# A change to a kernel

A Trainium2 kernel in Tile for eight cores. Each change is traced through the code before it is run; then its result is given, and at the end why.

## The inputs

From the reference program:

~~~python
kernel_name = 'mk_adj_resnorm_d2_adj_r2_12ec9a'
~~~

The reference program's inputs, by name, type and shape, before any split over the cores:

~~~text
x: bfloat16 [4096, 128]
adj: bfloat16 [4096, 4096]
L0_gnn_gcn_w: bfloat16 [128, 128]
L0_gnn_gcn_b: bfloat16 [128]
L0_gnn_ln_g: bfloat16 [128]
L0_gnn_ln_b: bfloat16 [128]
L0_gnn_w_in: bfloat16 [128, 512]
L0_gnn_conv_w: bfloat16 [256, 4]
L0_gnn_conv_b: bfloat16 [256]
L0_gnn_w_xp: bfloat16 [256, 40]
L0_gnn_w_dt: bfloat16 [8, 256]
L0_gnn_b_dt: bfloat16 [256]
L0_gnn_A_log: bfloat16 [256, 16]
L0_gnn_D_skip: bfloat16 [256]
L0_gnn_w_out: bfloat16 [256, 128]
L1_gnn_x2: bfloat16 [4096, 128]
L1_gnn_eps1: bfloat16 [1]
L1_gnn_eps2: bfloat16 [1]
L1_gnn_W1: bfloat16 [3, 128, 128]
L1_gnn_b1: bfloat16 [3, 128]
L1_gnn_W2: bfloat16 [3, 128, 128]
L1_gnn_b2: bfloat16 [3, 128]
L1_gnn_Wm: bfloat16 [128, 256]
L1_gnn_bm: bfloat16 [128]
~~~

## The kernel

This version passes the check below. Lines that stand in the diff are not repeated here, as marked.

~~~python
import numpy as np
from concourse import bass, mybir
dt = mybir.dt
BF, F32 = dt.bfloat16, dt.float32
ACT = mybir.ActivationFunctionType
OP = mybir.AluOpType
G = [list(range(8))]
# ... lines 8 to 13 stand in the diff
    ins = {n: t[tuple(slice(None) for _ in t.shape)] for n, t in ins.items()}
    V, S, P, T, Y = nc.vector, nc.scalar, nc.gpsimd, nc.tensor, nc.sync
    tabn = np.ones((8, 128, 1), np.float32)
    tabn[0] = 0.0
    table = nc.inline_tensor(tabn)
    with (
        tc.sbuf_pool(name="cst", bufs=1) as cst,
        tc.sbuf_pool(name="big", bufs=1) as big,
        tc.sbuf_pool(name="rot", bufs=2) as rot,
        tc.psum_pool(name="pw", bufs=3) as pw,
        tc.psum_pool(name="pe", bufs=2) as pe,
        tc.psum_pool(name="pb", bufs=2) as pb_,
        tc.psum_pool(name="py", bufs=1) as py_,
    ):
        def psw(shape=(128, 512), dtype=F32):
            return pw.tile(list(shape), dtype, tag="w", name="w")
        def rt_(shape, dtype, tag, bufs=2):
            return rot.tile(list(shape), dtype, tag=tag, name=tag, bufs=bufs)
        rcv = [big.tile([128, 8, 96], BF, name=f"rcv{k}") for k in range(NCH)]
        yr = [big.tile([128, 8, 32], BF, name=f"yr{k}") for k in range(NCH)]
        x1all = [big.tile([128, 8, 128], BF, name=f"x1all{k}") for k in range(NCH)]
        fin = [big.tile([128, 8, 256], BF, name=f"fin{i}") for i in range(2)]
        shared = [t[:] for t in rcv + yr + x1all + fin]
        with tc.collective(replica_groups=G, shared_outs=shared, sems=14) as cc:
            sem = list(cc.sems)
            def send(o, i, rearrange=None, repeat=None):
                s = sem.pop()
                inc = cc.remote_dma_broadcast_einops(o, i, remote_sem=s, rearrange=rearrange, repeat=repeat)
                cc.wait_inc(s, inc, acquire=[o])
            S.preload_act_table_set("natural_log_exp_and_others")
            ones = cst.tile([128, 128], BF, name="ones")
            V.memset(ones[:], 1.0)
            ident = cst.tile([128, 128], BF, name="ident")
            P.affine_select(out=ident[:], in_=ones[:], pattern=[[1, 128]], compare_op=OP.is_equal,
                            fill=0.0, base=0, channel_multiplier=-1)
            pid = Y.partition_id()
            pidg = P.partition_id()
            adjv = ins["adj"].rearrange("(k r) j -> k r j", k=NCH)
            adjr = [big.tile([128, 4096], BF, name=f"adjr{k}") for k in range(NCH)]
            adjh = big.tile([12, 4096], BF, name="adjh")
            x_sb = big.tile([128, 32, 128], BF, name="x_sb")
            x2_sb = big.tile([128, 32, 128], BF, name="x2_sb")
            Y.dma_start(out=adjr[0][:], in_=ins["adj"][bass.ds(pid * 128, 128), :])
            for k in range(NCH):
                Y.dma_start(out=adjh[3 * k:3 * k + 3, :], in_=ins["adj"][bass.ds((pid * 128 + (1024 * k + 4093) % 4096) % 4096, 3), :])
            xv = ins["x"].rearrange("(b p) d -> p b d", p=128)
            for i in range(2):
                Y.dma_start(out=x_sb[:, 16 * i:16 * i + 16, :], in_=xv[:, 16 * i:16 * i + 16, :])
            def ld(name, shape, src, eng, dtype=BF, **kw):
                t = cst.tile(list(shape), dtype, name=name)
                eng.dma_start(out=t[:], in_=src, **kw)
                return t
            row = lambda n: ins[n].rearrange("(o k) -> o k", o=1)
            col = lambda n: ins[n].rearrange("(p o) -> p o", o=1)
            pv = cst.tile([128, 16], BF, name="pv")
            gcn_w = ld("gcn_w", [128, 128], ins["L0_gnn_gcn_w"][:, :], S)
            w_in = ld("w_in", [128, 512], ins["L0_gnn_w_in"][:, :], S)
            P.dma_start(out=pv[:, 0:1], in_=col("L0_gnn_gcn_b"))
            P.dma_start(out=pv[:, 1:2], in_=col("L0_gnn_ln_g"))
            P.dma_start(out=pv[:, 2:3], in_=col("L0_gnn_ln_b"))
            convwb = ld("convwb", [128, 256, 4], ins["L0_gnn_conv_w"].partition_broadcast(128), P)
            w_xp = ld("w_xp", [128, 2, 40], ins["L0_gnn_w_xp"].rearrange("(h p) k -> p h k", p=128), P)
            w_dt = ld("w_dt", [8, 256], ins["L0_gnn_w_dt"][:, :], P)
            mk = ld("mk", [128, 1], table[bass.ds(pidg, 1), :, :].rearrange("o p k -> (o p) k"), P, dtype=F32)
            alog = ld("alog", [32, 16], ins["L0_gnn_A_log"].rearrange("(s c) n -> s c n", s=8)[bass.ds(pidg, 1), :, :].rearrange("o c n -> (o c) n"), P)
            convb = ld("convb", [1, 256], row("L0_gnn_conv_b"), P)
            brow = cst.tile([1, 288], BF, name="brow")
            V.memset(brow[:, 256:288], 0.0)
            P.dma_start(out=brow[:, 0:256], in_=row("L0_gnn_b_dt"))
            for k in range(1, NCH):
                Y.dma_start(out=adjr[k][:], in_=ins["adj"][bass.ds(pid * 128 + 1024 * k, 128), :])
            Dbc = ld("Dbc", [128, 256], ins["L0_gnn_D_skip"].partition_broadcast(128), Y)
            w_out = ld("w_out", [128, 2, 128], ins["L0_gnn_w_out"].rearrange("(h p) k -> p h k", p=128), Y)
            xown = ld("xown", [128, NCH, 128], ins["x"].rearrange("(k r) d -> k r d", k=NCH)[:, bass.ds(pid * 128, 128), :].rearrange("k p d -> p k d"), Y)
            bmb = ld("bmb", [128, 128], ins["L1_gnn_bm"].partition_broadcast(128), Y)
            W1 = ld("W1", [128, 3, 128], ins["L1_gnn_W1"].rearrange("l e d -> e l d"), Y)
            W2 = ld("W2", [128, 3, 128], ins["L1_gnn_W2"].rearrange("l e d -> e l d"), Y)
            Wm = ld("Wm", [128, 256], ins["L1_gnn_Wm"][:, :], Y)
            pv2 = cst.tile([128, 8], BF, name="pv2")
            for i in range(3):
                Y.dma_start(out=pv2[:, 2 + i:3 + i], in_=ins["L1_gnn_b1"][i, :].rearrange("(p o) -> p o", o=1))
                Y.dma_start(out=pv2[:, 5 + i:6 + i], in_=ins["L1_gnn_b2"][i, :].rearrange("(p o) -> p o", o=1))
            Y.dma_start(out=pv2[:, 0:1], in_=ins["L1_gnn_eps1"].partition_broadcast(128))
            Y.dma_start(out=pv2[:, 1:2], in_=ins["L1_gnn_eps2"].partition_broadcast(128))
            cen = cst.tile([128, 128], BF, name="cen")
            V.tensor_scalar(out=cen[:], in0=ident[:], scalar1=-1.0 / 128, scalar2=None, op0=OP.add)
            onesm = cst.tile([128, 128], BF, name="onesm")
            V.memset(onesm[:], 1.0 / 128)
            onef = cst.tile([128, 1], F32, name="onef")
            V.memset(onef[:], 1.0)
            epsb = cst.tile([128, 1], F32, name="epsb")
            V.memset(epsb[:], 1e-5)
            sel0 = cst.tile([128, 8], BF, name="sel0")
            sel = cst.tile([128, 8], BF, name="sel")
            P.affine_select(out=sel0[:], in_=ones[:, 0:8], pattern=[[-16, 8]], compare_op=OP.is_ge,
                            fill=0.0, base=0, channel_multiplier=1)
            P.affine_select(out=sel[:], in_=sel0[:], pattern=[[16, 8]], compare_op=OP.is_ge,
                            fill=0.0, base=15, channel_multiplier=-1)
            pvf = cst.tile([128, 3], F32, name="pvf")
            V.tensor_copy(out=pvf[:], in_=pv[:, 0:3])
            wc = cst.tile([128, 4, 256], BF, name="wc")
            for k in range(4):
                V.tensor_tensor(out=wc[:, k, :], in0=w_in[:, 0:256], in1=convwb[:, :, k], op=OP.mult)
            negA = cst.tile([32, 16], F32, name="negA")
            S.activation(out=negA[:], in_=alog[:], func=ACT.Exp)
            V.tensor_scalar(out=negA[:], in0=negA[:], scalar1=-1.0, scalar2=None, op0=OP.mult)
            selA = cst.tile([32, 4, 8, 16], BF, name="selA")
            P.affine_select(out=selA[:].rearrange("p g c n -> p (g c) n"), in_=negA[:].unsqueeze(1).to_broadcast([32, 32, 16]),
                            pattern=[[-1, 32], [0, 16]], compare_op=OP.is_equal, fill=0.0, base=0, channel_multiplier=1)
            selC = cst.tile([96, 8, 16], BF, name="selC")
            P.affine_select(out=selC[:], in_=ones[0:96, :].rearrange("p (c n) -> p c n", c=8), pattern=[[0, 8], [-1, 16]],
                            compare_op=OP.is_equal, fill=0.0, base=-80, channel_multiplier=1)
            W288 = cst.tile([128, 2, 288], BF, name="W288")
            wxT = cst.tile([8, 2, 128], BF, name="wxT")
            ps = psw([8, 2, 128], BF)
            for h in range(2):
                T.transpose(ps[:, h, :], w_xp[:, h, 0:8], ident[:])
            V.tensor_copy(out=wxT[:], in_=ps[:])
            ps = psw([128, 2, 256])
            for h in range(2):
                T.matmul(ps[:, h, :], lhsT=wxT[:, h, :], rhs=w_dt[:], start=True, stop=True)
            V.tensor_copy(out=W288[:, :, 0:256], in_=ps[:])
            V.tensor_copy(out=W288[:, :, 256:288], in_=w_xp[:, :, 8:40])
            adjT = big.tile([128, 32, NCH, 132], BF, name="adjT")
            uT = [big.tile([128, 256], BF, name=f"uT{k}") for k in range(NCH)]
            duT = [big.tile([128, 256], BF, name=f"duT{k}") for k in range(NCH)]
# ... lines 140 to 195 stand in the diff
                             stop=False, skip_group_check=True)
                for h in range(2):
                    for j in range(4):
# ... lines 199 to 381 stand in the diff
~~~

## The check

Each version is built for the chip and then run in the instruction-level simulator with its race detector on. The run must end, and the outputs must be finite and agree with the reference within bounds. A version can fail by a data race, a semaphore race, a deadlock, NaN or inf, wrong values, a read of memory that it has not written, or a refusal by the build. The simulator fills memory that was never written with NaN and refuses most reads of bytes that still belong to an earlier tile. Tile gives a tile its slot at its first write; tiles of one tag take their slots in the order in which the code first writes them, while other ready work may be reordered; a deadlock over slots is found when the kernel is built. The race detector takes semaphore waits and drains, with what follows from them, as order. Queue order serves between TensorE's matmuls and transposes, except in the row-tile case below; on another engine it does not order a compute instruction's write after an earlier compute instruction's read, whatever the distance. It also counts as data races, when nothing orders them, two engines on one PSUM bank and 32-partition quadrant, reads included; two matmuls from different row tiles of one tiling mode into one bank and quadrant; and two Pool instructions in which different Q7 cores both read or both write the same 16 partitions, the cores being counted from each operand's start partition. A wait on an engine's compute instruction covers its earlier compute instructions. Most reads of SBUF or PSUM bytes last written under another tensor's name are refused, padding included.

## Change 1, to the kernel above

~~~diff
--- before.py
+++ after.py
@@ -8,6 +8,85 @@
 NCH = 4
 def input_shard_spec():
     return {}
+class Plan:
+    def __init__(self, res, lat=0.17):
+        self.free = {"PE": 0.0, "ACT": 0.0, "DVE": 0.0, "POOL": 0.0}
+        self.tok = {}
+        self.res = {n: [0.0] * c for n, c in res.items()}
+        self.lat = lat
+        self.streams = []
+    def add(self, prio, gen, start=0.0):
+        st = {"p": prio, "g": gen, "t": start, "e": None}
+        st["n"] = next(gen, None)
+        if st["n"] is not None:
+            self.streams.append(st)
+    def est(self, st):
+        o = st["n"]
+        t = 0.0
+        for d in o.get("deps", ()):
+            if d not in self.tok:
+                return None
+            a, e = self.tok[d]
+            t = max(t, a, )
+        best = None
+        for r in o.get("acq", ()):
+            if not self.res[r]:
+                return None
+            t = max(t, self.res[r][0])
+        for i, (e, c) in enumerate(o["eng"]):
+            s = t
+            if o.get("chain", True):
+                s = max(s, st["t"] + (self.lat if st["e"] not in (None, e) else 0.0))
+            s = max(s, self.free[e])
+            f = s + c + o.get("pen", (0,) * 4)[i]
+            if best is None or f < best[0]:
+                best = (f, s, e, c)
+        return best
+    def run(self):
+        while self.streams:
+            cand = []
+            for st in self.streams:
+                b = self.est(st)
+                if b is not None:
+                    cand.append((b, st))
+            assert cand, [(st["n"], st["p"]) for st in self.streams]
+            s0 = min(b[1] for b, _ in cand)
+            e0 = next(b[2] for b, _ in cand if b[1] == s0)
+            b, st = min(((b, st) for b, st in cand if b[2] == e0 and b[1] <= s0 + 0.15),
+                        key=lambda x: (x[1]["p"], x[0][1]))
+            _, s, e, c = b
+            o = st["n"]
+            f = s + c
+            self.free[e] = f
+            st["t"], st["e"] = f, e
+            for r in o.get("acq", ()):
+                self.res[r].pop(0)
+            for r in o.get("rel", ()):
+                self.res[r].append(f + self.lat)
+                self.res[r].sort()
+            for t, extra in o.get("out", ()):
+                self.tok[t] = (f + self.lat + extra, e)
+            try:
+                st["n"] = st["g"].send(e)
+            except StopIteration:
+                self.streams.remove(st)
+def op(eng, cost=None, deps=(), out=(), acq=(), rel=(), chain=True, pen=None):
+    if isinstance(eng, str):
+        eng = [(eng, cost)]
+    if isinstance(out, str):
+        out = [(out, 0.0)]
+    one = lambda v: (v,) if isinstance(v, str) else tuple(v)
+    d = {"eng": eng, "deps": one(deps), "out": [(o, 0.0) if isinstance(o, str) else o for o in out],
+         "acq": one(acq), "rel": one(rel), "chain": chain}
+    if pen:
+        d["pen"] = pen
+    return d
+def mm(cols):
+    return max(0.03, cols * 0.00060)
+def ac(n, ptr=0, sb=0):
+    return 0.051 + n / 1200 + 0.042 * sb + 0.093 * ptr
+def dv(n, rate=1, ptr=0):
+    return (62 + n / rate) / 960 + 0.06 * ptr
 def kernel(tc, ins, outs):
     nc = tc.nc
     out = outs[0][:, :]
@@ -140,56 +219,86 @@
             szT = [big.tile([128, 256], BF, name=f"szT{k}") for k in range(NCH)]
             res = [big.tile([128, 128], F32, name=f"res{k}") for k in range(NCH)]
             hTs = [big.tile([128, 131], BF, name=f"hT{k}") for k in range(NCH)]
+            def both(o, i, e):
+                if e == "DVE":
+                    V.tensor_copy(out=o, in_=i)
+                else:
+                    S.activation(out=o, in_=i, func=ACT.Copy)
+            EV = lambda n: [("ACT", ac(n)), ("DVE", dv(n))]
             def transposes(k):
-                for g in range(4):
-                    ps = psw([128, 8, 128], BF)
-                    for j in range(8):
-                        b = g * 8 + j
-                        T.transpose(ps[:, j, :], adjr[k][:, b * 128:(b + 1) * 128], ident[:])
-                    dst = adjT[:, g * 8:(g + 1) * 8, k, 4:132]
-                    if k == 0 and g % 2 == 0:
-                        V.tensor_copy(out=dst, in_=ps[:])
-                    else:
-                        S.activation(out=dst, in_=ps[:], func=ACT.Copy)
+                ps = {}
+                def tp():
+                    for g in range(4):
+                        yield op("PE", mm(1024), deps=f"adj{k}", acq="w", out=f"tp{k}{g}", chain=False)
+                        ps[g] = psw([128, 8, 128], BF)
+                        for j in range(8):
+                            b = g * 8 + j
+                            T.transpose(ps[g][:, j, :], adjr[k][:, b * 128:(b + 1) * 128], ident[:])
+                def ev():
+                    for g in range(4):
+                        e = yield op(EV(1024), deps=f"tp{k}{g}", rel="w", out=f"adjT{k}", chain=False, pen=(0, 0.0 if k == 0 else 1.5))
+                        both(adjT[:, g * 8:(g + 1) * 8, k, 4:132], ps[g][:], e)
+                return tp(), ev()
             def halos():
+                yield op("PE", 1.3, deps="halo", acq="w")
                 ps = psw([128, 32, 12], BF)
                 for b in range(32):
                     T.transpose(ps[:, b, :], adjh[:, b * 128:(b + 1) * 128], ident[0:12, 0:12])
+                yield op("DVE", dv(384), rel="w", out="halos")
                 V.tensor_copy(out=adjT[:, :, :, 1:4], in_=ps[:].rearrange("p b (k r) -> p b k r", k=NCH))
-            def silu(ps, o):
+            def silu(ps, o, deps=(), rel=(), out=()):
+                yield op("DVE", dv(256), deps=deps, rel=rel)
                 vc = rt_([128, 256], F32, "vc")
                 V.tensor_scalar(out=vc[:], in0=ps, scalar1=-40.0, scalar2=None, op0=OP.max)
+                yield op("ACT", 3 * ac(256, sb=1) + 0.2)
                 e = rt_([128, 256], F32, "ve")
                 S.activation(out=e[:], in_=vc[:], func=ACT.Exp, scale=-1.0)
                 S.activation(out=e[:], in_=e[:], func=ACT.Ln, bias=onef[:])
                 S.activation(out=e[:], in_=e[:], func=ACT.Exp, scale=-1.0)
+                yield op("DVE", dv(256), out=out)
                 V.tensor_tensor(out=o, in0=vc[:], in1=e[:], op=OP.mult)
             def front(k):
                 n = 131
+                yield op("PE", mm(16 * n), deps=["xa", f"adjT{k}", "halos"], acq="w")
                 pa = psw()
-                for b in range(32):
-                    T.matmul(pa[:, 0:n], lhsT=x_sb[:, b, :], rhs=adjT[:, b, k, 1:132], start=(b == 0), stop=(b == 31))
+                for b in range(16):
+                    T.matmul(pa[:, 0:n], lhsT=x_sb[:, b, :], rhs=adjT[:, b, k, 1:132], start=(b == 0), stop=False)
+                yield op("PE", mm(16 * n), deps="xb")
+                for b in range(16, 32):
+                    T.matmul(pa[:, 0:n], lhsT=x_sb[:, b, :], rhs=adjT[:, b, k, 1:132], start=False, stop=(b == 31))
+                e = yield op(EV(n), rel="w", pen=(0.1, 0))
                 axs = rt_([128, 131], BF, "axs")
-                V.tensor_copy(out=axs[:], in_=pa[:, 0:n])
+                both(axs[:], pa[:, 0:n], e)
+                yield op("PE", mm(n), acq="w")
                 p2 = psw()
                 T.matmul(p2[:, 0:n], lhsT=gcn_w[:], rhs=axs[:], start=True, stop=True)
+                e = yield op([("ACT", ac(n, 1)), ("DVE", dv(n, 1, 1))], rel="w", pen=(0.1, 0))
                 hr = rt_([128, 131], BF, "hr")
-                V.tensor_scalar(out=hr[:], in0=p2[:, 0:n], scalar1=pvf[:, 0:1], scalar2=0.0, op0=OP.add, op1=OP.max)
+                if e == "DVE":
+                    V.tensor_scalar(out=hr[:], in0=p2[:, 0:n], scalar1=pvf[:, 0:1], scalar2=0.0, op0=OP.add, op1=OP.max)
+                else:
+                    S.activation(out=hr[:], in_=p2[:, 0:n], func=ACT.Relu, bias=pvf[:, 0:1])
+                yield op("PE", mm(n), acq="w")
                 p3 = psw()
                 T.matmul(p3[:, 0:n], lhsT=cen[:], rhs=hr[:], start=True, stop=True)
+                yield op("ACT", ac(n))
                 sq = rt_([128, 131], BF, "sq")
                 S.activation(out=sq[:], in_=p3[:, 0:n], func=ACT.Square)
+                yield op("PE", mm(n), acq="w")
                 p4 = psw()
                 T.matmul(p4[:, 0:n], lhsT=onesm[:], rhs=sq[:], start=True, stop=True)
+                yield op("ACT", 2 * ac(n, sb=1) + 0.1, rel="w")
                 rs = rt_([128, 131], F32, "rs")
                 S.activation(out=rs[:], in_=p4[:, 0:n], func=ACT.Ln, bias=epsb[:])
                 S.activation(out=rs[:], in_=rs[:], func=ACT.Exp, scale=-0.5)
+                yield op("DVE", dv(n, 1, 1) + dv(n, 4, 1) + (0.13 if k == 0 else 0), rel="w", out=f"hT{k}")
                 hn = rt_([128, 131], BF, "hn")
                 V.scalar_tensor_tensor(out=hn[:], in0=p3[:, 0:n], scalar=pvf[:, 1:2], in1=rs[:], op0=OP.mult, op1=OP.mult)
                 hT = hTs[k]
                 V.tensor_scalar(out=hT[:], in0=hn[:], scalar1=pvf[:, 2:3], scalar2=None, op0=OP.add)
                 if k == 0:
                     V.tensor_scalar(out=hT[:, 0:3], in0=hT[:, 0:3], scalar1=mk[:], scalar2=None, op0=OP.mult)
+                yield op("PE", mm(1300), acq="w")
                 px = psw([128, 2, 128])
                 for h in range(2):
                     T.matmul(px[:, h, :], lhsT=convb[:, h * 128:(h + 1) * 128], rhs=ones[0:1, :], start=(h == 0),
@@ -199,183 +308,288 @@
                         T.matmul(px[:, h, :], lhsT=wc[:, j, h * 128:(h + 1) * 128], rhs=hT[:, j:j + 128],
                                  start=False, stop=(j == 3), skip_group_check=True)
                 u = rt_([128, 2, 128], BF, "u")
-                silu(px[:].rearrange("p h t -> p (h t)"), u[:].rearrange("p h t -> p (h t)"))
+                yield from silu(px[:].rearrange("p h t -> p (h t)"), u[:].rearrange("p h t -> p (h t)"), rel="w")
+                yield op("PE", mm(900), acq="w")
                 pt = psw()
                 T.matmul(pt[:, 0:288], lhsT=ones[0:1, :], rhs=brow[:], start=True, stop=False)
                 for h in range(2):
                     T.matmul(pt[:, 0:288], lhsT=u[:, h, :], rhs=W288[:, h, :], start=False, stop=(h == 1))
+                snd = rt_([128, 8, 96], BF, "snd")
+                e = rt_([128, 256], F32, "se")
+                yield op("DVE", dv(256))
+                V.tensor_scalar(out=e[:], in0=pt[:, 0:256], scalar1=40.0, scalar2=None, op0=OP.min)
+                yield op("PE", mm(256), acq="w")
                 pu = psw([128, 2, 128], BF)
                 for h in range(2):
                     T.transpose(pu[:, h, :], u[:, h, :], ident[:])
-                snd = rt_([128, 8, 96], BF, "snd")
-                e = rt_([128, 256], F32, "se")
-                V.tensor_scalar(out=e[:], in0=pt[:, 0:256], scalar1=40.0, scalar2=None, op0=OP.min)
-                S.activation(out=uT[k][:], in_=pu[:].rearrange("p h t -> p (h t)"), func=ACT.Copy)
+                yield op("ACT", 2 * ac(256, sb=1) + 0.1)
                 S.activation(out=e[:], in_=e[:], func=ACT.Exp)
                 S.activation(out=e[:], in_=e[:], func=ACT.Ln, bias=onef[:])
+                yield op("ACT", ac(256), rel="w", out=f"uT{k}")
+                S.activation(out=uT[k][:], in_=pu[:].rearrange("p h t -> p (h t)"), func=ACT.Copy)
+                yield op("DVE", dv(256), chain=False)
                 V.tensor_copy(out=snd[:, :, 64:96], in_=pt[:, 256:288].unsqueeze(1).to_broadcast([128, 8, 32]))
                 r8 = lambda ap: ap.rearrange("p (s c) -> p s c", s=8)
+                yield op("DVE", dv(256) + dv(256, 2), deps=f"uT{k}", rel="w")
                 V.tensor_tensor(out=snd[:, :, 0:32], in0=r8(pt[:, 0:256]), in1=r8(e[:]), op=OP.max)
                 V.tensor_tensor(out=snd[:, :, 32:64], in0=snd[:, :, 0:32], in1=r8(uT[k][:]), op=OP.mult)
+                yield op("POOL", 0.06, out=[(f"rcv{k}", 1.6)])
                 send(rcv[k][:], snd[:], rearrange="R p S f -> S p R f")
             def zbranch(k):
+                yield op("PE", mm(256), deps=f"hT{k}", acq="w")
                 pz = psw()
                 T.matmul(pz[:, 0:256], lhsT=hTs[k][:, 3:131], rhs=w_in[:, 256:512], start=True, stop=True)
-                silu(pz[:, 0:256], szT[k][:])
+                yield from silu(pz[:, 0:256], szT[k][:], rel="w")
+                yield op([("DVE", dv(256, 2)), ("POOL", 0.55)], deps=f"uT{k}", out=f"z{k}", pen=(0.5, 0))
                 V.tensor_tensor(out=duT[k][:], in0=uT[k][:], in1=Dbc[:], op=OP.mult)
             hl = [None] * 4
             pyt = py_.tile([128, 2, 8, 32], F32, name="pyt")
-            pc = [0]
+            NU = 8
             def scan(k):
+                rT, Cr, dA, pbt, hst, hct = {}, {}, {}, {}, {}, {}
+                ys = rt_([128, 8, 32], BF, "ys")
                 py = pyt[:, k % 2, :, :]
-                ys = rt_([128, 8, 32], BF, "ys")
-                for q in range(2):
-                    rs = slice(4 * q, 4 * q + 4)
-                    pr = psw([96, 4, 128], BF)
-                    for r in range(4):
-                        T.transpose(pr[:, r, :], rcv[k][:, 4 * q + r, :], ident[:])
-                    rT = rt_([96, 512], BF, "rT")
-                    S.activation(out=rT[:], in_=pr[:].rearrange("p r t -> p (r t)"), func=ACT.Copy)
-                    pC = pe.tile([128, 512], F32, tag="e", name="e")
-                    T.matmul(pC[:], lhsT=selC[64:96].rearrange("p c n -> p (c n)"), rhs=rT[64:96, :], start=True, stop=True)
-                    Cr = rt_([128, 4, 128], BF, "Cr")
-                    S.activation(out=Cr[:].rearrange("p r t -> p (r t)"), in_=pC[:], func=ACT.Copy)
-                    for g in range(4):
-                        pd = pe.tile([128, 512], F32, tag="e", name="e")
-                        T.matmul(pd[:], lhsT=selA[:, g, :, :].rearrange("p c n -> p (c n)"), rhs=rT[0:32, :], start=True, stop=True)
-                        dA = rt_([128, 512], F32, "dA", 4)
-                        S.activation(out=dA[:], in_=pd[:], func=ACT.Exp)
-                        bT = rt_([128, 4, 8, 16], BF, "bT", 4)
-                        P.tensor_tensor(out=bT[:], in0=rcv[k][:, rs, 32 + 8 * g:40 + 8 * g].unsqueeze(3).to_broadcast([128, 4, 8, 16]),
-                                        in1=rcv[k][:, rs, 64:80].unsqueeze(2).to_broadcast([128, 4, 8, 16]), op=OP.mult)
-                        pb = pb_.tile([128, 4, 128], F32, tag="b", name="b")
+                def prep():
+                    for q in range(2):
+                        yield op("PE", mm(512), deps=f"rcv{k}", acq=["w", "rT"])
+                        pr = psw([96, 4, 128], BF)
                         for r in range(4):
-                            T.matmul(pb[:, r, :], lhsT=bT[:, r, :, :].rearrange("p c n -> p (c n)"), rhs=ident[:], start=True, stop=True)
-                        hs = rt_([128, 4, 128], BF, "hs", 4)
-                        V.tensor_tensor_scan(out=hs[:].rearrange("p r t -> p (r t)"), data0=dA[:],
-                                             data1=pb[:].rearrange("p r t -> p (r t)"),
-                                             initial=(0.0 if hl[g] is None else hl[g][:]), op0=OP.mult, op1=OP.add)
-                        if not (k == NCH - 1 and q == 1):
-                            hl[g] = rt_([128, 1], F32, f"hl{g}")
-                            S.activation(out=hl[g][:], in_=hs[:, 3, 127:128], func=ACT.Copy)
-                        hc = rt_([128, 4, 128], BF, "hc", 4)
-                        pc[0] += 1
-                        eng = P if pc[0] % 2 and not (k == NCH - 1 and q == 1) else V
-                        eng.tensor_tensor(out=hc[:], in0=hs[:], in1=Cr[:], op=OP.mult)
-                        for r in range(4):
-                            T.matmul(py[:, 4 * q + r, 8 * g:8 * g + 8], lhsT=hc[:, r, :], rhs=sel[:], start=True, stop=True)
-                    S.activation(out=ys[:, rs, :], in_=py[:, rs, :], func=ACT.Copy)
-                send(yr[k][:], ys[:], rearrange="R p S f -> S p R f")
-            def lnorm(s, o, k):
+                            T.transpose(pr[:, r, :], rcv[k][:, 4 * q + r, :], ident[:])
+                        e = yield op(EV(512), rel="w", pen=(0, 0.4))
+                        rT[q] = rt_([96, 512], BF, "rT")
+                        both(rT[q][:], pr[:].rearrange("p r t -> p (r t)"), e)
+                        for g in range(4):
+                            if g == 1:
+                                yield op("PE", mm(512), acq="e")
+                                pC = pe.tile([128, 512], F32, tag="e", name="e")
+                                T.matmul(pC[:], lhsT=selC[64:96].rearrange("p c n -> p (c n)"), rhs=rT[q][64:96, :], start=True, stop=True)
+                                e = yield op(EV(512), acq="Cr", rel="e", out=f"Cr{k}{q}", pen=(0, 0.4))
+                                Cr[q] = rt_([128, 4, 128], BF, "Cr")
+                                both(Cr[q][:].rearrange("p r t -> p (r t)"), pC[:], e)
+                            yield op("PE", mm(512), acq="e", rel=("rT" if g == 3 else ()))
+                            pd = pe.tile([128, 512], F32, tag="e", name="e")
+                            T.matmul(pd[:], lhsT=selA[:, g, :, :].rearrange("p c n -> p (c n)"), rhs=rT[q][0:32, :], start=True, stop=True)
+                            yield op("ACT", ac(512), acq="dA", rel="e", out=f"dA{k}{q}{g}")
+                            dA[q, g] = rt_([128, 512], F32, "dA", 5)
+                            S.activation(out=dA[q, g][:], in_=pd[:], func=ACT.Exp)
+                def bprod():
+                    for q in range(2):
+                        rs = slice(4 * q, 4 * q + 4)
+                        for g in range(4):
+                            e = yield op([("POOL", 1.0), ("DVE", 0.6)], deps=f"rcv{k}", acq="bT", out=f"bT{k}{q}{g}", chain=False, pen=(0, 1.0))
+                            bT = rt_([128, 4, 8, 16], BF, "bT", 5)
+                            (P if e == "POOL" else V).tensor_tensor(
+                                out=bT[:], in0=rcv[k][:, rs, 32 + 8 * g:40 + 8 * g].unsqueeze(3).to_broadcast([128, 4, 8, 16]),
+                                in1=rcv[k][:, rs, 64:80].unsqueeze(2).to_broadcast([128, 4, 8, 16]), op=OP.mult)
+                            pbt[q, g, 0] = bT
+                def bmm():
+                    for q in range(2):
+                        for g in range(4):
+                            yield op("PE", mm(512), deps=f"bT{k}{q}{g}", acq="b", rel="bT", out=f"pb{k}{q}{g}", chain=False)
+                            pb = pb_.tile([128, 4, 128], F32, tag="b", name="b")
+                            for r in range(4):
+                                T.matmul(pb[:, r, :], lhsT=pbt[q, g, 0][:, r, :, :].rearrange("p c n -> p (c n)"), rhs=ident[:],
+                                         start=True, stop=True)
+                            pbt[q, g] = pb
+                def scans():
+                    for q in range(2):
+                        for g in range(4):
+                            yield op("DVE", 1.15, deps=[f"dA{k}{q}{g}", f"pb{k}{q}{g}"] + ([f"hl{g}{2 * k + q - 1}"] if 2 * k + q else []),
+                                     acq="hs", rel=["b", "dA"], out=f"hs{k}{q}{g}", chain=False)
+                            hs = rt_([128, 4, 128], BF, "hs", 5)
+                            hst[q, g] = hs
+                            V.tensor_tensor_scan(out=hs[:].rearrange("p r t -> p (r t)"), data0=dA[q, g][:],
+                                                 data1=pbt[q, g][:].rearrange("p r t -> p (r t)"),
+                                                 initial=(0.0 if hl[g] is None else hl[g][:]), op0=OP.mult, op1=OP.add)
+                def hls():
+                    for q in range(2):
+                        for g in range(4):
+                            if not (k == NCH - 1 and q == 1):
+                                yield op("ACT", 0.1, deps=f"hs{k}{q}{g}", out=f"hl{g}{2 * k + q}", chain=False)
+                                hl[g] = rt_([128, 1], F32, f"hl{g}")
+                                S.activation(out=hl[g][:], in_=hst[q, g][:, 3, 127:128], func=ACT.Copy)
+                def outs_():
+                    for q in range(2):
+                        rs = slice(4 * q, 4 * q + 4)
+                        for g in range(4):
+                            last = k == NCH - 1 and q == 1
+                            e = yield op([("POOL", 1.11), ("DVE", 0.335)], deps=[f"hs{k}{q}{g}", f"Cr{k}{q}"], acq="hc",
+                                         rel=["hs"] + (["Cr"] if g == 3 else []), pen=(0, 0.0 if last else 1.5), chain=False)
+                            hc = rt_([128, 4, 128], BF, "hc", 5)
+                            (P if e == "POOL" else V).tensor_tensor(out=hc[:], in0=hst[q, g][:], in1=Cr[q][:], op=OP.mult)
+                            yield op("PE", 0.12, rel="hc")
+                            for r in range(4):
+                                T.matmul(py[:, 4 * q + r, 8 * g:8 * g + 8], lhsT=hc[:, r, :], rhs=sel[:], start=True, stop=True)
+                        e = yield op(EV(128))
+                        both(ys[:, rs, :], py[:, rs, :], e)
+                    yield op("POOL", 0.06, out=[(f"yr{k}", 1.4)])
+                    send(yr[k][:], ys[:], rearrange="R p S f -> S p R f")
+                return prep(), bprod(), bmm(), scans(), hls(), outs_()
+            def lnorm(s, o):
+                yield op("DVE", 0.45)
                 st = rt_([128, 6], F32, "st")
                 mv = rt_([128, 2], F32, "mv")
                 rt = rt_([128, 1], F32, "rt")
                 V.bn_stats(out=st[:], in_=s)
                 V.bn_aggr(out=mv[:], in_=st[:])
+                yield op("ACT", 0.4)
                 S.activation(out=rt[:], in_=mv[:, 1:2], func=ACT.Ln, bias=epsb[:])
                 S.activation(out=rt[:], in_=rt[:], func=ACT.Exp, scale=-0.5)
+                yield op("DVE", dv(128, 2, 2))
                 V.tensor_scalar(out=o, in0=s, scalar1=mv[:, 0:1], scalar2=rt[:], op0=OP.subtract, op1=OP.mult)
                 return mv, rt
             def gate(k):
+                yield op("DVE", 2 * dv(256, 2), deps=[f"yr{k}", f"z{k}"])
                 yg = rt_([128, 256], BF, "yg")
                 V.tensor_tensor(out=yg[:], in0=yr[k][:].rearrange("p s c -> p (s c)"), in1=duT[k][:], op=OP.add)
                 V.tensor_tensor(out=yg[:], in0=yg[:], in1=szT[k][:], op=OP.mult)
+                yield op("PE", mm(256), acq="w")
                 pg = psw([128, 2, 128], BF)
                 for h in range(2):
                     T.transpose(pg[:, h, :], yg[:, h * 128:(h + 1) * 128], ident[:])
+                e = yield op(EV(256), rel="w")
                 ygd = rt_([128, 2, 128], BF, "ygd")
-                V.tensor_copy(out=ygd[:], in_=pg[:])
+                both(ygd[:], pg[:], e)
+                yield op("PE", mm(256), acq="w")
                 po = psw()
                 for h in range(2):
                     T.matmul(po[:, 0:128], lhsT=ygd[:, h, :], rhs=w_out[:, h, :], start=(h == 0), stop=(h == 1))
+                yield op("DVE", dv(128), rel="w")
                 s1 = rt_([128, 128], F32, "s1")
                 V.tensor_tensor(out=s1[:], in0=po[:, 0:128], in1=xown[:, k, :], op=OP.add)
                 x1 = rt_([128, 128], BF, "x1")
-                mv, rt = lnorm(s1[:], x1[:], k)
+                mv, rt = yield from lnorm(s1[:], x1[:])
+                yield op("POOL", 0.06, out=[(f"x1{k}", 2.0)])
                 send(x1all[k][:], x1[:], repeat="R p f -> S p R f")
+                yield op("POOL", 0.7, out=f"res{k}")
                 P.tensor_scalar(out=res[k][:], in0=s1[:], scalar1=mv[:, 0:1], scalar2=rt[:], op0=OP.subtract, op1=OP.mult)
                 P.tensor_tensor(out=res[k][:], in0=res[k][:], in1=bmb[:], op=OP.add)
             WT = cst.tile([128, 8, 128], BF, name="WT")
             pvf2 = cst.tile([128, 8], F32, name="pvf2")
             def weights():
+                yield op("DVE", 0.3)
                 V.tensor_copy(out=pvf2[:], in_=pv2[:])
+                e2 = cst.tile([128, 2], F32, name="e2")
+                V.tensor_scalar(out=e2[:], in0=pvf2[:, 0:2], scalar1=2.0, scalar2=None, op0=OP.add)
                 for m, W in enumerate((W1, W2)):
-                    e2 = cst.tile([128, 1], F32, name=f"e2{m}")
-                    V.tensor_scalar(out=e2[:], in0=pvf2[:, m:m + 1], scalar1=2.0, scalar2=None, op0=OP.add)
+                    yield op("PE", mm(384), acq="w")
                     ps = psw([128, 3, 128], BF)
                     for l in range(3):
                         T.transpose(ps[:, l, :], W[:, l, :], ident[:])
-                    S.activation(out=WT[:, m * 3, :], in_=ps[:, 0, :], func=ACT.Copy, scale=e2[:])
+                    yield op("ACT", ac(384) + 0.2, rel="w")
+                    S.activation(out=WT[:, m * 3, :], in_=ps[:, 0, :], func=ACT.Copy, scale=e2[:, m:m + 1])
                     S.activation(out=WT[:, m * 3 + 1:m * 3 + 3, :], in_=ps[:, 1:3, :], func=ACT.Copy)
+                yield op("PE", mm(256), acq="w")
                 ps = psw([128, 2, 128], BF)
                 for m in range(2):
                     T.transpose(ps[:, m, :], Wm[:, m * 128:(m + 1) * 128], ident[:])
+                yield op("ACT", ac(256), rel="w", out="WT")
                 S.activation(out=WT[:, 6:8, :], in_=ps[:], func=ACT.Copy)
             def axmm(pa, xs, j0, j1, b0):
                 for b in range(j0, j1):
                     T.matmul(pa[:].rearrange("p (k t) -> p k t", k=NCH), lhsT=xs[:, b - b0, :], rhs=adjT[:, b, :, 4:132],
                              start=(b == 0), stop=(b == 31))
+            o = {}
             def mlp(m, pa):
-                cur = [rt_([128, 256], BF, f"ml{q}") for q in range(2)]
-                V.tensor_copy(out=cur[0][:], in_=pa[:, 0:256])
-                S.activation(out=cur[1][:], in_=pa[:, 256:512], func=ACT.Copy)
-                for l in range(3):
-                    for q in range(2):
-                        nxt = rt_([128, 256], BF, f"ml{q}") if l < 2 or m == 0 else big.tile([128, 256], BF, name=f"o2{q}")
+                def half(q):
+                    eng = ("DVE", "ACT")[q]
+                    sl = slice(256 * q, 256 * q + 256)
+                    c = (dv(256, 1, 1), ac(256, 1))[q]
+                    yield op(eng, c, deps=f"ax{m}", rel="w" if q else ())
+                    cur = rt_([128, 256], BF, f"ml{q}")
+                    both(cur[:], pa[0][:, sl], eng)
+                    for l in range(3):
+                        yield op("PE", mm(256), deps="WT", acq="w")
+                        nxt = rt_([128, 256], BF, f"ml{q}") if l < 2 else big.tile([128, 256], BF, name=f"o{m}{q}")
                         pm = psw()
-                        T.matmul(pm[:, 0:256], lhsT=WT[:, m * 3 + l, :], rhs=cur[q][:], start=True, stop=True)
+                        T.matmul(pm[:, 0:256], lhsT=WT[:, m * 3 + l, :], rhs=cur[:], start=True, stop=True)
+                        yield op(eng, c, rel="w", out=f"o{m}{q}{l}")
                         b = pvf2[:, 2 + 3 * m + l:3 + 3 * m + l]
                         if q == 0:
                             V.tensor_scalar(out=nxt[:], in0=pm[:, 0:256], scalar1=b, scalar2=0.0, op0=OP.add, op1=OP.max)
                         else:
                             S.activation(out=nxt[:], in_=pm[:, 0:256], func=ACT.Relu, bias=b)
-                        cur[q] = nxt
-                return cur
-            transposes(0)
-            halos()
-            front(0)
-            with tc.issue_after(cc.last_trigger.ins):
-                P.dma_start(out=x2_sb[:], in_=ins["L1_gnn_x2"].rearrange("(b p) d -> p b d", p=128))
-            transposes(1)
-            front(1)
-            transposes(2)
-            front(2)
-            scan(0)
-            transposes(3)
-            front(3)
-            zbranch(0)
-            zbranch(1)
-            scan(1)
-            gate(0)
-            zbranch(2)
-            weights()
-            scan(2)
-            gate(1)
-            zbranch(3)
-            pa2 = psw()
-            axmm(pa2, x2_sb, 0, 32, 0)
-            o2 = mlp(1, pa2)
-            scan(3)
-            pa1 = psw()
-            axmm(pa1, x1all[0], 0, 8, 0)
-            axmm(pa1, x1all[1], 8, 16, 8)
-            gate(2)
-            axmm(pa1, x1all[2], 16, 24, 16)
-            gate(3)
-            axmm(pa1, x1all[3], 24, 32, 24)
-            o1 = mlp(0, pa1)
+                        cur = nxt
+                    o[m, q] = cur
+                return half(0), half(1)
+            pax = {0: [None], 1: [None]}
+            def ax2():
+                for i in range(8):
+                    yield op("PE", mm(2048), deps=["x2"] + [f"adjT{k}" for k in range(NCH)], acq="w" if i == 0 else (), out="ax1" if i == 7 else ())
+                    if i == 0:
+                        pax[1][0] = psw()
+                    axmm(pax[1][0], x2_sb, 4 * i, 4 * i + 4, 0)
+            def ax1():
+                for k in range(NCH):
+                    for i in range(2):
+                        yield op("PE", mm(2048), deps=[f"x1{k}", "o122", "o112"][:1] + ["o102", "o112"], acq="w" if k == 0 and i == 0 else (),
+                                 out="ax0" if k == NCH - 1 and i == 1 else ())
+                        if k == 0 and i == 0:
+                            pax[0][0] = psw()
+                        axmm(pax[0][0], x1all[k], 8 * k + 4 * i, 8 * k + 4 * i + 4, 8 * k)
             outv = out.rearrange("(k r p) d -> p r k d", k=NCH, p=128)
-            for q in range(2):
+            def fina(q):
+                yield op("PE", mm(256), deps=[f"o1{q}2", f"o0{q}2"], acq="w")
                 pm = psw([128, 2, 128])
                 for a in range(2):
-                    cs = slice(a * 128, (a + 1) * 128)
-                    T.matmul(pm[:, a, :], lhsT=o2[q][:, cs], rhs=WT[:, 7, :], start=True, stop=False)
-                    T.matmul(pm[:, a, :], lhsT=o1[q][:, cs], rhs=WT[:, 6, :], start=False, stop=True)
+                    T.matmul(pm[:, a, :], lhsT=o[1, q][:, a * 128:(a + 1) * 128], rhs=WT[:, 7, :], start=(a == 0), stop=False,
+                             skip_group_check=True)
+                yield op("PE", mm(256), deps=[f"o0{q}2"])
+                for a in range(2):
+                    T.matmul(pm[:, a, :], lhsT=o[0, q][:, a * 128:(a + 1) * 128], rhs=WT[:, 6, :], start=False, stop=True,
+                             skip_group_check=True)
                 xo = rt_([128, 2, 128], BF, "xo")
+                s2 = rt_([128, 2, 128], F32, "s2")
+                st = rt_([128, 2, 6], F32, "st2")
+                mv = rt_([128, 2, 2], F32, "mv2")
+                rt = rt_([128, 2, 1], F32, "rt2")
+                yield op("DVE", 0.9 + 2 * dv(128), deps=[f"res{2 * q}", f"res{2 * q + 1}"], rel="w")
                 for a in range(2):
-                    s2 = rt_([128, 128], F32, "s2", 4)
-                    V.tensor_tensor(out=s2[:], in0=pm[:, a, :], in1=res[2 * q + a][:], op=OP.add)
-                    lnorm(s2[:], xo[:, a, :], 2 * q + a)
+                    V.tensor_tensor(out=s2[:, a, :], in0=pm[:, a, :], in1=res[2 * q + a][:], op=OP.add)
+                    V.bn_stats(out=st[:, a, :], in_=s2[:, a, :])
+                    V.bn_aggr(out=mv[:, a, :], in_=st[:, a, :])
+                yield op("ACT", 0.4)
+                S.activation(out=rt[:], in_=mv[:, :, 1:2], func=ACT.Ln, bias=epsb[:])
+                S.activation(out=rt[:], in_=rt[:], func=ACT.Exp, scale=-0.5)
+                yield op("DVE", 2 * dv(128, 2, 2))
+                for a in range(2):
+                    V.tensor_scalar(out=xo[:, a, :], in0=s2[:, a, :], scalar1=mv[:, a, 0:1], scalar2=rt[:, a, :],
+                                    op0=OP.subtract, op1=OP.mult)
+                yield op("POOL", 0.06)
                 send(fin[q][:], xo[:].rearrange("p a d -> p (a d)"), repeat="R p f -> S p R f")
                 for a in range(2):
                     Y.dma_start(out=outv[:, :, 2 * q + a, :], in_=fin[q][:, :, a * 128:(a + 1) * 128])
+            def x2load():
+                yield op("POOL", 0.55, deps="rcv0s", out=[("x2", 9.0)])
+                P.dma_start(out=x2_sb[:], in_=ins["L1_gnn_x2"].rearrange("(b p) d -> p b d", p=128))
+            plan = Plan({"w": 3, "e": 2, "b": 2, "dA": 5, "bT": 5, "hs": 5, "hc": 5, "rT": 2, "Cr": 2})
+            for e in plan.free:
+                plan.free[e] = 16.5
+            for n, t in (("adj0", 16.6), ("halo", 16.9), ("xa", 19.8), ("xb", 22.6), ("adj1", 25.8), ("adj2", 29.0), ("adj3", 32.2)):
+                plan.tok[n] = (t, "SP")
+            def addall(p, gens):
+                for g in gens:
+                    plan.add(p, g)
+            plan.add(-1, halos())
+            addall(0, transposes(0))
+            plan.add(1, front(0))
+            plan.tok["rcv0s"] = (35.5, "POOL")
+            plan.add(2, x2load())
+            for k in range(1, NCH):
+                addall(10 * k - 4, transposes(k))
+                plan.add(10 * k - 5, front(k))
+            for k in range(NCH):
+                for i, g in enumerate(scan(k)):
+                    plan.add(10 * k + 7 + 0.1 * (3, 2, 1, 4, 0, 5)[i], g)
+                plan.add(10 * k + 9, zbranch(k))
+                plan.add(10 * k + 14 if k < 3 else 0, gate(k))
+            plan.add(30, weights(), 50.0)
+            plan.add(31, ax2(), 50.0)
+            addall(32, mlp(1, pax[1]))
+            plan.add(33, ax1())
+            addall(34, mlp(0, pax[0]))
+            for q in range(2):
+                plan.add(35, fina(q))
+            ET = mybir.EngineType
+            with tc.manual_schedule(engines={ET.PE, ET.Activation, ET.DVE, ET.Pool}):
+                plan.run()
~~~

### Trace

1. Hunks in order.
   - Hunk 1 adds `Plan`, `op`, `mm`, `ac`, `dv`: a build-time list scheduler over generators, with tokens, slot counts and priorities.
   - Hunk 2 makes `transposes`, `halos`, `silu` and `front` into generators and splits the 32 `pa` matmuls 16/16. It touches `adjT`, tag "w" and the rot tags.
   - Hunk 3 does the same for the rest of `front`, `zbranch`, `scan` (tags dA, bT, hs, hc at 5), `gate`, `weights`, `mlp`, `ax1`/`ax2` and `fina`. It then fills the plan and runs it under `tc.manual_schedule` for PE, Activation, DVE and Pool.

2. How code order arises. `st["n"] = st["g"].send(e)` runs the body after a `yield` when that op is picked, so pick order is the order in which instructions are written. A read picked before its write is a read of old bytes; Tile draws a dependency only from accesses already written in the code. The tokens alone must therefore guarantee write before read.

3. Token of the transposed adjacency. In `ev`, every group g has `out=f"adjT{k}"`. `run` does `self.tok[t] = (f + self.lat + extra, e)`, so the token exists after group 0 and is overwritten by later ones. `front(k)` waits on `deps=["xa", f"adjT{k}", "halos"]`; its second half waits only on `deps="xb"`. Question: can `front(k)` be picked before all four groups are evacuated? The times and the priorities decide, so they are run by hand.

4. k=0. `mm(1024)`=0.614, `ac(1024)`=0.904, `dv(1024)`=1.131.
   - tp00 is at 16.6–17.214; halos (priority -1) at 17.214–18.514; ev00 on ACT at 17.384–18.289.
   - tp01 is at 18.514–19.128; the halos copy on DVE ends 19.149; tp02 is at 19.128–19.743; ev01 on ACT at 19.298–20.202, token 20.372.
   - tp03 starts at 19.743 and ends 20.357; ev02 on DVE at 19.913, token 21.214; ev03 on ACT at 20.527, token 21.601.
   - `front(0)` could start no earlier than 20.372 and then 21.214, and each time the next ev had a smaller start. It goes at 21.601, after all four groups. k=0 is sound.

5. `front(0)` up to the arrival of adj1 at 25.8.
   - pa ends 22.859, then 24.116; axs on DVE ends 24.487; p2 is at 24.657–24.736; hr on DVE ends 25.167.
   - p3 is at 25.337–25.416; Square on ACT is at 25.586–25.746.
   - p4 is possible at 25.916, inside the 0.15 window after tp10's 25.8, and priority 1 wins: 25.916–25.994. Two "w" slots are now held.

6. k=1, first groups. `transposes(1)` has priority 10-4=6 and `front(1)` has 10-5=5, so `front(1)` ranks ahead of its own producer.
   - tp10 is at 25.994–26.609 and takes the last "w". The Ln/Exp pair on ACT is at 26.164–26.668, releasing a slot at 26.838.
   - ev10 on ACT is at 26.779–27.683 (DVE carries a 1.5 penalty); token adjT1=27.853.
   - tp11 is at 26.838–27.452. The hT step on DVE is at 26.838–27.388, releasing at 27.558.
   - At 27.558, px of `front(0)` (priority 1) beats tp12: 27.558–28.338.
   - ev11 on ACT is at 27.683–28.587; token adjT1=28.757.
   - At 28.338 tp12 goes (front(1) is at 28.757, outside the window; zbranch(0) has priority 9): 28.338–28.952, token tp12=29.122.
   - The silu max on DVE is at 28.508–28.839, so "w" holds 28.757 and 29.009.

7. The pick at 28.952. PE is free. `front(1)` has s=max(28.952, 28.757, 28.757)=28.952, with `xa` and `halos` long set. tp13 has s=28.952 as well. ev12 is at 29.122 or later and silu's ACT op at 29.009, so the smallest start is on PE. Priority 5 beats 6, so `front(1)` is picked: 28.952–30.210. Its matmuls b=0..15 read groups 0 and 1, written by ev10 and ev11. Nothing is lost yet.

8. The next PE pick. silu's ACT op is at 29.009, cost 3·0.306+0.2=1.118, ending 30.127. ev12 follows on ACT at 30.127, before 30.21. At 30.210 the second half of `front(1)` has s=30.210 and priority 5; tp13 has s=30.210 and priority 6. `front(0)`'s pt needs the DVE product first (from 30.297), so it is not in the window to 30.36. The second half wins. It writes `for b in range(16, 32)` with `rhs=adjT[:, b, k, 1:132]`, k=1. Blocks 24..31, columns 4:132, are written only by ev13, which needs tp13, and tp13 has not been picked. The token overwrite does not help, since this yield waits only on "xb".

9. Is anything earlier in those bytes? `adjT` is one `big` tile with bufs=1, with no memset; the halos copy writes `[:, :, :, 1:4]` only. So `adjT[:, 24:32, 1, 4:132]` has never been written when the PE instructions stand in order. With PE under the manual schedule, tp13 follows these matmuls on PE, so ev13 cannot precede them: this holds on every timing. The margins (0.195 against the token, exact ties on s) are not a matter of rounding.

10. Other places, briefly.
   - `scan`'s tokens are unique per (k, q, g).
   - `ax2` also trusts adjT tokens, but it starts at 50, when all groups are likely done.
   - `mlp` releases "w" from half 1 alone while half 0 may still read `pa`. Tile's own release waits on all readers, so at worst PE stalls.
   - `fina` uses one `start` for two column ranges of a bank. The Trainium skill's PSUM page says a later matmul without the first flag overwrites where bits are clear, so that holds.
   - Pool's `P.tensor_tensor` operands in `scan` are all in SBUF.

11. Forecast. The certain fault is step 8: the PE reads a quarter of `adjT` for k=1 before any write. Memory never written holds NaN, and NaN would run through `pa`, but the first event is the read of unwritten memory. The other suspicions are possible at most or close.

Verdict before the run: it reads memory that it has not written, or goes out of bounds (chance of passing: 6 in 100).

### Result

The version read memory that it had not written, or went out of bounds.

~~~text
concourse.bass_interp.WorkerFailure: Worker process crashed during simulation: 1 (exit code 1), 2 (exit code 1), 3 (exit code 1), 4 (exit code 1), 5 (exit code 1), 6 (exit code 1), 8 (exit code 1)
Worker 1 raised RuntimeError: Attempt to read data for sbuf tensor adjT_242 (id: 60) accessed memory that's partially uninitialized
(The other workers' errors are in this exception's `raised`, and on stderr.)
~~~

## Trying a fix

Step 8 found it: `adjT_242`, partially uninitialized, is what the second `pa` half of `front(1)` reads. The slip is `out=f"adjT{k}"` on every group in `ev`. The token must stand for all four evacuations; publishing it only at g=3 serves `front` and `ax2` alike.

~~~diff
--- before.py
+++ after.py
@@ -237,5 +237,5 @@
                 def ev():
                     for g in range(4):
-                        e = yield op(EV(1024), deps=f"tp{k}{g}", rel="w", out=f"adjT{k}", chain=False, pen=(0, 0.0 if k == 0 else 1.5))
+                        e = yield op(EV(1024), deps=f"tp{k}{g}", rel="w", out=(f"adjT{k}" if g == 3 else ()), chain=False, pen=(0, 0.0 if k == 0 else 1.5))
                         both(adjT[:, g * 8:(g + 1) * 8, k, 4:132], ps[g][:], e)
                 return tp(), ev()
~~~

One generator yields the four `ev` ops in order, so the token at g=3 follows the writing of all four copies. `front(k)` and `ax2` can then no longer be picked early, and `front(1)` takes no "w" slot while tp13 still needs one. The later picks shift. An order in which rotating tiles such as "vc", or the "w" release by one half of `mlp`, close a cycle is the remaining risk, since the failed run never reached those parts. Chance of passing: 80 in 100.

The patched version passed the check.

The pass confirms the cure; the patched version was not run on a chip. It gives up the overlap of the first 16 `pa` matmuls, which need groups 0 and 1 only, with the later evacuations. "the failed run never reached those parts" is false: a slot deadlock is found at the build, and that run had reached the simulator. `mlp` still releases "w" from half 1 alone, a place to mend.

## Why change 1 failed

The rule lies in `est` and `run`: the deps of an op forbid its pick only while `d not in self.tok`, and a token exists from its first producer on. A later producer, once picked, only moves the earliest start. A token with several producers therefore guarantees no order after the first. Before the change, the code wrote all of `transposes(1)` ahead of `front(1)`. By the code, a chip would be harmed too: the matmuls precede their own producer on PE and would consume whatever SBUF held (not run).

The trace in hindsight. The forecast was right. Steps 7 and 8 decided it: the tie at 28.952, then the one at 30.210, both won by priority 5 over 6. Recounted from `mm`, `ac` and `dv`, the times agree to about 0.002. Step 10's "all groups are likely done" for `ax2` was a guess that the failing run does not settle; in the patched version the token it waits on exists only once group 3 is picked, so the guess is no longer needed. Step 10's "at worst PE stalls" for `mlp` was too mild: with the order on each engine fixed, a "w" tile written in the code before half 0's read of `pa` could also close a cycle of waits, which the build refuses. The pass shows only that the order picked in the patched version closes none.

To carry over. When a change lets a build-time scheduler decide the order in which instructions are written, check that a token shared by several producers cannot release a consumer after the first of them, above all where the consumer outranks its producers.
